# A change to a kernel

A Trainium2 kernel in raw Bass. Each change is traced through the code before it is run; then its result is given, and at the end why.

## The inputs

From the reference program:

~~~python
kernel_name = 'mk_gnn_resnorm_d4_gnn_r8_8be140'
~~~

The reference program's inputs, by name, type and shape:

~~~text
x: float32 [6250, 128]
src: int32 [106250]
dst: int32 [106250]
edge_attr_32: float32 [106250, 32]
edge_attr_50: float32 [106250, 50]
edge_weight: float32 [106250]
L0_gnn_Wq: float32 [8, 128, 16]
L0_gnn_bq: float32 [8, 16]
L0_gnn_Wk: float32 [8, 128, 16]
L0_gnn_bk: float32 [8, 16]
L0_gnn_Wv: float32 [8, 128, 16]
L0_gnn_bv: float32 [8, 16]
L0_gnn_We: float32 [8, 16]
L0_gnn_Wskip: float32 [8, 128, 16]
L0_gnn_bskip: float32 [8, 16]
L0_gnn_Wo: float32 [128, 128]
L0_gnn_bo: float32 [128]
L0_gnn_gamma: float32 [128]
L0_gnn_beta: float32 [128]
L1_gnn_W1: float32 [128, 288]
L1_gnn_b1: float32 [128]
L1_gnn_W2: float32 [128, 128]
L1_gnn_b2: float32 [128]
L1_gnn_Wu: float32 [128, 128]
L1_gnn_bu: float32 [128]
L1_gnn_gamma: float32 [128]
L1_gnn_beta: float32 [128]
L2_gnn_mlp_w0: float32 [128, 50]
L2_gnn_mlp_b0: float32 [128]
L2_gnn_mlp_w2: float32 [128, 128]
L2_gnn_mlp_b2: float32 [128]
L2_gnn_lin1_w: float32 [128, 128]
L2_gnn_lin2_w: float32 [128, 128]
L2_gnn_lin2_b: float32 [128]
L2_gnn_lin_w: float32 [128, 128]
L2_gnn_lin_b: float32 [128]
L3_gnn_W_in: float32 [128, 128]
L3_gnn_b_in: float32 [128]
L3_gnn_W_out: float32 [128, 128]
L3_gnn_b_out: float32 [128]
L3_gnn_w_ih: float32 [384, 256]
L3_gnn_w_hh: float32 [384, 128]
L3_gnn_b_ih: float32 [384]
L3_gnn_b_hh: float32 [384]
~~~

## The kernel

This version passes the check below. Parts that the changes do not touch are left out, as marked.

~~~python
from contextlib import ExitStack
import concourse.bass as bass
from concourse import mybir
F32 = mybir.dt.float32
I32 = mybir.dt.int32
BF16 = mybir.dt.bfloat16
ALU = mybir.AluOpType
ACT = mybir.ActivationFunctionType
AX_X = mybir.AxisListType.X
PE_ENGINE = mybir.EngineType.PE
DVE_ENGINE = mybir.EngineType.DVE
SP_ENGINE = mybir.EngineType.SP
ACT_ENGINE = mybir.EngineType.Activation
P = 128
N = 6250
E = 106250
F = 128
H = 8
D = F // H
A1, A2 = 32, 50
NB = -(-N // P)
NT = NB + 1
U = 4
R = 4
TILES = -(-(E // P + NB) // (U * R)) * U * R
BATCHES = TILES // U
# ... lines 27 to 41 left out
C_EX, C_EW, C_CNT, C_END = F, F + H, F + 2 * H, F + 2 * H + 1
# ... lines 43 to 47 left out
ACC0, ACC_N = 0, NT * C_END + 6
B1_0 = ACC_N
B1_N = 2 * H * 8 * P - ACC_N
B2_0 = B1_0 + B1_N
# ... lines 52 to 58 left out
LAG = 8
# ... lines 60 to 65 left out
BUCKET_ENDS = [(-(-(n + 1) * TILES // NB) - 1) // U for n in range(NB)]
BUCKET_AT = {k: n for n, k in enumerate(BUCKET_ENDS)}
assert BATCHES % CB == 0 and VALS > LAG and LINKS0 + TILES + CHUNKS * (CT + 1) <= QUERY0 and QUERY0 + NT * QW <= ARENA
def at_least(eng, sem, value, tick):
    if isinstance(value, int):
        if value > 0:
            eng.wait_ge(sem, value)
        return
    eng.wait_ge(sem, value)
    eng.sem_inc(tick, 1)
def rounds(eng, count, ring, step, peeled=1):
    for k in range(count):
        step(k, k // ring, k % ring)
def staggered(eng, count, ring, parts, peeled=2):
    def step(k, i, r):
        for lag, part in parts:
# ... lines 82 to 88 left out
def bias(c, name):
    a, b = BIASES[name]
    return c.bias_rows[:, a:b]
# ... lines 92 to 94 left out
    def semaphore(self, name):
        self.used.append(self.nc.alloc_semaphore(name=name))
        return self.used[-1]
# ... lines 98 to 101 left out
def arena(c, start, shape, dtype=F32):
# ... lines 103 to 116 left out
def over(ap, n):
    return ap.unsqueeze(1).broadcast_to([ap.shape[0], n, ap.shape[1]])
def stage_setup(nc, c, t, first_weights):
    with ExitStack() as ctx:
        sem = lambda n: c.semaphore(n)
        loaded, base, ready, cleared = sem("su_loaded"), sem("su_base"), sem("su_ready"), sem("su_cleared")
        ints, copied, weights = sem("su_ints"), sem("su_copied"), sem("su_weights")
        jint = ctx.enter_context(nc.sbuf_tensor("jint", [P, TILES], I32))
        pint = ctx.enter_context(nc.sbuf_tensor("pint", [P, 8], I32))
        loads = [(c.src_i, t["src"].rearrange("(p n) -> p n", p=P)),
                 (c.dst_i, t["dst"].rearrange("(p n) -> p n", p=P))]
# ... lines 128 to 141 left out
        block = ctx.enter_context(nc.Block())
# ... lines 143 to 169 left out
        def _(act):
            bias_steps(act, "s")
            act.wait_ge(loaded, 16 * (len(loads) + 2))
            act.activation(c.src_f, c.src_i, ACT.Copy).then_inc(copied, 1)
            act.activation(c.dst_f, c.dst_i, ACT.Copy).then_inc(copied, 1)
        @block.vector
        def _(dve):
            dve.memset(c.x[:, N // P:NT, :], 0.0).then_inc(cleared, 1)
            dve.memset(c.eps[:, :], LN_EPS).then_inc(cleared, 1)
            dve.wait_ge(ints, 2)
            dve.tensor_copy(c.j[:, :], jint[:, :]).then_inc(ready, 1)
            dve.tensor_copy(c.part[:, :], pint[:, 0:1]).then_inc(ready, 1)
            dve.wait_ge(ready, 2)
            dve.tensor_scalar(c.bounds[:, :], c.j[:, 0:NB], float(P), float(P), ALU.mult, ALU.add).then_inc(ready, 1)
            bias_steps(dve, "v")
def stage_lists(nc, c, t, q_full):
    with ExitStack() as ctx:
        sem = lambda n: c.semaphore(n)
        sb = lambda n, s, d: ctx.enter_context(nc.sbuf_tensor(n, s, d))
        pb = lambda n, s: ctx.enter_context(nc.psum_tensor(n, s, F32))
        v, m = sem("li_v"), sem("li_m")
        gathered, floats, stored = sem("li_gathered"), sem("li_floats"), sem("li_stored")
        small, tiles_i = sb("li_small", [P, 8], F32), sb("li_tiles", [P, 1], I32)
# ... lines 193 to 209 left out
        block = ctx.enter_context(nc.Block())
# ... lines 211 to 224 left out
                done(dve.tensor_tensor(by_we[:, :, :], q_full[:, at, 0:F], over(c.w["we"][:, :], PIECE), ALU.mult))
# ... lines 226 to 320 left out
        def _(pool):
            pool.wait_ge(v, V["columns"])
            for k in range(JC):
                pool.indirect_dma_start(fields_i[:, k, :, :].rearrange("p e f -> p (e f)"), None, c.edges,
                                        bass.IndirectOffsetOnAxis(cols_i[:, k:k + 1], 0)).then_inc(gathered, 16)
            pool.wait_ge(v, V["tooksrc"])
            gather_rows(pool, c, c.kv, c.kv_ring, c.kv_arrived, [], range(R))
        @block.sync
        def _(sp):
            sp.wait_ge(v, V["rows"])
            full, rest = TILES // P, TILES % P
            sp.dma_start(c.local_rows[0:full * P, :].rearrange("(k j) f -> j k f", j=P), rows_bf[:, 0:full, :]).then_inc(stored, 16)
            sp.dma_start(c.local_rows[full * P:TILES, :], rows_bf[0:rest, full, :]).then_inc(stored, 16)
            sp.wait_ge(v, V["breaks"])
            sp.dma_start(c.breaks[0:full * P, :].rearrange("(k j) f -> j k f", j=P), breaks[:, 0:full, :]).then_inc(stored, 16)
            sp.dma_start(c.breaks[full * P:TILES, :], breaks[0:rest, full, :]).then_inc(stored, 16)
            sp.wait_ge(stored, 64)
        @block.scalar
        def _(act):
            act.wait_ge(gathered, 16 * JC)
            for f in range(2):
                act.activation(fields[:, f, :, :], fields_i[:, :, :, f], ACT.Copy).then_inc(floats, 1)
            act.activation(fields[:, 2, :, :], fields_i[:, :, :, 2].bitcast(F32), ACT.Copy).then_inc(floats, 1)
# ... lines 344 to 395 left out
def sweep(nc, c, name, sources, products, vector=None, scalar=None, store=None, beside=None):
    with ExitStack() as ctx:
        sem = lambda n: c.semaphore(name + n)
# ... lines 399 to 406 left out
        ring = ctx.enter_context(nc.sbuf_tensor(name + "_ring", [P, G, 384], F32)) if store else None
        pt = ctx.enter_context(nc.psum_tensor(name + "_pt", [P, G, 512], F32))
        po = ctx.enter_context(nc.psum_tensor(name + "_po", [P, G, 512], F32))
        block = ctx.enter_context(nc.Block())
        @block.gpsimd
        def _(pool):
            def stage(k, i, q):
                at_least(pool, turned, k - G + 1, tick)
                for s, (src, m) in enumerate(sources):
                    pool.tensor_copy(fixed[:, q, s, 0:m], src(k)).then_inc(staged, 1)
            staggered(pool, NT, G, [(0, stage)])
# ... lines 418 to 455 left out
            def _(dve):
                def take(k, i, q):
                    at_least(dve, multiplied, k + 1, tick)
                    vector(dve, k, po[:, q, :]).then_inc(vec, 1)
                    if beside:
                        beside(dve, k)
                staggered(dve, NT, G, [(0, take)])
        if beside and not vector:
            @block.vector
            def _(dve):
                for k in range(NT):
                    beside(dve, k)
        if store:
            @block.sync
            def _(sp):
                def send(k, i, q):
                    at_least(sp, sca, n_sca * (k + 1), tick)
                    for dram, a, b in store(k):
                        sp.dma_start(dram, ring[:, q, a:b]).then_inc(stored[q], 16)
                staggered(sp, NT, G, [(0, send)])
                for q in range(G):
                    sp.wait_ge(stored[q], -(-(NT - q) // G) * 16 * n_store)
# ... lines 478 to 480 left out
        block = ctx.enter_context(nc.Block())
# ... lines 482 to 488 left out
        def _(dve):
            run(dve, "v")
        @block.scalar
        def _(act):
            run(act, "s")
# ... lines 494 to 498 left out
        block = ctx.enter_context(nc.Block())
# ... lines 500 to 509 left out
        def _(dve):
            run(dve, "v")
        @block.scalar
        def _(act):
            run(act, "s")
        if beside:
            @block.gpsimd
            def _(pool):
                for at in pieces:
                    beside(pool, at).then_inc(made, 1)
                run(pool, "p")
                if behind:
                    behind(pool)
# ... lines 523 to 535 left out
def norm_stage(nc, c, name, y, squares, small, first=(), affine=None, plus=None, behind=None):
# ... lines 537 to 539 left out
    gamma, beta = affine
# ... lines 541 to 543 left out
    ] + norm_steps(c, y, squares, small, c.x),
                beside=lambda pool, at: pool.tensor_tensor(plus[:, at, :], c.x[:, at, :], over(beta, PIECE), ALU.add), behind=behind)
# ... lines 546 to 553 left out
def gather_rows(pool, c, table, ring, arrived, freed, batches=range(BATCHES)):
    for k in batches:
        i, r = k // R, k % R
        for sem, per in freed:
# ... lines 558 to 561 left out
        for u in range(U):
            index = c.gather_i[:, k * U + u:k * U + u + 1]
# ... lines 564 to 570 left out
def bucket_in_turn(nc, c, n, engine):
    return nc.values_load_multi_w_load_instructions(
        c.order[:, n:n + 1], engines=(engine,), min_val=0, max_val=NB - 1,
        skip_runtime_bounds_check_because="the vector engine made them within these bounds")[1][0]
# ... lines 575 to 578 left out
def of_bucket(whole, at, a=0, b=None):
    return whole[:, bass.ds(at, 1), a:b if b else whole.shape[2]].rearrange("p one f -> p (one f)")
class Adds:
    def __init__(self, nc, dve, acc, buckets, psum, width, k, summed, added, tick):
        self.which = loaded_values(nc, buckets, k, DVE_ENGINE, NT - 1)
        self.dve, self.acc, self.psum, self.width, self.k, self.added, self.tick = dve, acc, psum, width, k, added, tick
        self.summed = summed
    def one(self, u):
        if u == 0:
            at_least(self.dve, self.summed, self.k + 1, self.tick)
        before = self.k * U + u
        if not isinstance(before, int) or before > 0:
            self.dve.wait_ge(self.added, before)
        to = self.acc[:, bass.ds(self.which[u], 1), 0:self.width].rearrange("p one f -> p (one f)")
        self.dve.tensor_tensor(to, to, self.psum[:, u, 0:self.width], ALU.add).then_inc(self.added, 1)
def between(make_adds, steps):
    adds = None
    for n in range(max(U, len(steps))):
# ... lines 597 to 599 left out
            adds = make_adds()
        if adds and n < U:
            adds.one(n)
# ... lines 603 to 609 stand in the diff
        pb = lambda n, s: ctx.enter_context(nc.psum_tensor("at_" + n, s, F32))
        acc, values = arena(c, ACC0, [NT, C_END]), arena(c, VALS0, [VALS, U, F])
        link = arena(c, LINKS0, [TILES], BF16)
# ... lines 613 to 615 left out
        ring, rows, hot_t = c.kv_ring, sb("rows", [P, R, U * P], BF16), sb("hot_t", [P, 2, U, P])
        prod, we, alpha = sb("prod", [P, 2, U, F]), sb("we", [P, 2, H, CT]), sb("alpha", [P, 2, H, CT])
        pen, run, top = sb("pen", [P, 2, P + 1]), sb("run", [P, P]), sb("top", [P, P])
        ex, hot, msg = sb("ex", [P, 2, H, CT]), sb("hot", [P, 2, U, P]), sb("msg", [P, 2, U, C_END])
        ends, state, state_back = sb("ends", [1, H, CT + 1]), sb("state", [1, H, CT + 1]), sb("state_back", [1, H, CT])
        pass_on, pass_back = sb("pass_on", [1, H, CT + 1]), sb("pass_back", [1, H, CT])
# ... lines 622 to 630 stand in the diff
        scored, turned, scanned, rowed, spread, walked, backed, carried = (sem(n) for n in ("scored", "turned", "scanned", "rowed", "spread", "walked", "backed", "carried"))
# ... lines 632 to 638 stand in the diff
            return s % CB, s // CB - 1
        @block.gpsimd
        def _(pool):
# ... lines 642 to 649 stand in the diff
                    n = k // CB
                    if n == 0:
                        sp.wait_ge(start, 4)
# ... lines 653 to 658 stand in the diff
                q = k % 2
                which = loaded_values(nc, c.bucket_d, k, PE_ENGINE, NT - 1)
                at_least(pe, hots_t, 2 * (k + 1), None)
                at_least(pe, weighed, k - 1, None)
                at_least(pe, producted, k - 1, None)
                for u in range(U):
                    ins = pe.matmul(pq[:, q, u, 0:QW], hot_t[:, q, u, :],
# ... lines 666 to 671 stand in the diff
                pe.transpose(p_row[0:1, R_LAST], from_last, c.ident[:, :])
                return pe.transpose(p_row[0:1, R_FIRST], from_first, c.ident[:, :])
            def turn_runs(n):
# ... lines 675 to 685 left out
            def rank_one(n):
# ... lines 687 to 690 left out
                pe.matmul(p_row[:, R_ACC], lhs, minus[0:1, :], start=False, stop=True).then_inc(ranked, 1)
            def total(k):
# ... lines 693 to 697 left out
                for u in range(U):
                    if u % 2 == 0:
                        at_least(pe, added, U * (k - 1) + u + 2, None)
# ... lines 701 to 710 stand in the diff
                    turn_runs(n)
                    turn_carries(n)
                if ph == 3 and 0 <= n < CHUNKS:
# ... lines 714 to 719 left out
        def _(act):
            act.preload_act_table_set("natural_log_exp_and_others")
            def turned_hot(k):
# ... lines 723 to 726 left out
                act.activation(to, rows[:, r, :], ACT.Abs, bias=c.part[:, 0:1], scale=-1.0).then_inc(hots_t, 1)
# ... lines 728 to 742 left out
            def exps(k):
# ... lines 744 to 746 left out
                act.activation(msg[:, k % 2, :, C_EX:C_EW], ex[:, n % 2, :, at:at + U].rearrange("p h u -> p u h"), ACT.Copy).then_inc(exs, 1)
            def spreads(n):
                heads = lambda ap: ap.unsqueeze(1).broadcast_to([1, H, ap.shape[1]])
# ... lines 750 to 752 left out
                act.activation(pass_back[0:1, :, :], heads(back[0:1, n, :]), ACT.Copy).then_inc(spread, 1)
                act.activation(pass_on[0:1, :, :], heads(through[0:1, n, 0:CT + 1]), ACT.Copy).then_inc(spread, 1)
            def carries(n):
                act.wait_ge(backed, n + 1)
                act.activation(carry[:, :], p_turn[:, T_CARRY:T_CARRY + 2], ACT.Copy).then_inc(carried, 1)
            def exponents(n):
# ... lines 759 to 761 left out
                act.activation(ex[:, n % 2, :, :].rearrange("p h t -> p (h t)"), alpha[:, n % 2, :, :].rearrange("p h t -> p (h t)"), ACT.Exp).then_inc(exped, 1)
                act.wait_ge(fallen, 3 * (n + 1))
# ... lines 764 to 769 stand in the diff
                    turned_hot(0)
                if 0 <= s - LAG < BATCHES:
                    edge_hot(s - LAG)
# ... lines 773 to 779 left out
                    spreads(n)
                if ph == 2 and 0 <= n < CHUNKS:
# ... lines 782 to 787 stand in the diff
            def prepare(ins):
                m[0] += 1
# ... lines 790 to 792 left out
            dve.memset(msg[:, :, :, C_CNT:C_END], 1.0).then_inc(start, 1)
# ... lines 794 to 869 left out
            def weigh(k):
                q, n, at = k % 2, k // CB, k % CB * U
                of = ex[:, n % 2, :, at:at + U].rearrange("p h u -> p u h")
# ... lines 873 to 875 left out
            def message(k):
                q, n, at = k % 2, k // CB, k % CB * U
                dve.wait_ge(valued, k + 1)
                dve.tensor_tensor(msg[:, q, :, 0:F].rearrange("p u (h d) -> p u h d", d=D),
                                  ex[:, n % 2, :, at:at + U].rearrange("p h u -> p u h").unsqueeze(3).broadcast_to([P, U, H, D]),
                                  values[:, k % VALS, :, :].rearrange("p u (h d) -> p u h d", d=D), ALU.mult).then_inc(messages, 1)
            def rescale(n, which):
# ... lines 883 to 885 left out
                dve.scalar_tensor_tensor(out=to, in0=p_row[:, R_ACC], scalar=1.0, in1=to, op0=ALU.add, op1=ALU.mult).then_inc(rescaled, 1)
            def add(k, u, which):
                if u % 2 == 0:
                    dve.wait_ge(summed, 2 * k + 1 + u // 2)
                if u == 0 and k % CB == 0:
                    dve.wait_ge(rescaled, k // CB + 1)
# ... lines 892 to 897 stand in the diff
                ka, km = s - LAG - 1, s - LAG
                adding = 0 <= ka < BATCHES
                which = loaded_values(nc, c.bucket_d, ka, DVE_ENGINE, NT - 1) if adding else None
# ... lines 901 to 923 left out
                    add(ka, 2, which[2])
                if 0 <= km < BATCHES:
# ... lines 926 to 932 stand in the diff
        sb = lambda n, s, d=F32: ctx.enter_context(nc.sbuf_tensor(name + n, s, d))
        pb = lambda n, s: ctx.enter_context(nc.psum_tensor(name + n, s, F32))
        ring = sb("ring", [P, R, U, F])
# ... lines 936 to 939 left out
        hots, summed, added, start, tick = (sem(n) for n in ("hots", "summed", "added", "start", "tick"))
# ... lines 941 to 946 left out
        if layer == 1:
# ... lines 948 to 955 left out
            sums, sums_t, plus, mid, y, t, z, x_new, x_t = (sb(n, [P, P]) for n in ("sums", "sums_t", "plus", "mid", "y", "t", "z", "x_new", "x_t"))
            keep = sb("keep", [P, 3, F])
            stat, mean, root = sb("stat", [P, 2, 6]), sb("mean", [P, 2, 2]), sb("root", [P, 2, 2])
            pn = pb("pn", [P, 4, 512])
            joined, summed_t, copied_t, updated, added_x, moments, rooted = (sem(n) for n in ("joined", "summed_t", "copied_t", "updated", "added_x", "moments", "rooted"))
            shifted, moments2, renewed, turned_x, copied_x, projected, kept, held = (
                sem(n) for n in ("shifted", "moments2", "renewed", "turned_x", "copied_x", "projected", "kept", "held"))
            row_sent = [sem(f"row_sent{n}") for n in range(3)]
        if layer == 2:
# ... lines 965 to 970 left out
            stat, mean, root = sb("stat", [P, 6]), sb("mean", [P, 2]), sb("root", [P, 2])
            joined, joined_t, copied_t, mixed, softened, rounded, turned_s, copied_s = (
                sem(n) for n in ("joined", "joined_t", "copied_t", "mixed", "softened", "rounded", "turned_s", "copied_s"))
# ... lines 974 to 982 left out
        block = ctx.enter_context(nc.Block())
# ... lines 984 to 986 left out
        def _(pool):
            gather_rows(pool, c, table, ring, arrived, [(freed, 1)])
            if layer == 1:
                by_tile, slots = arena(c, SPOTS0, [JC, P]), c.slots.rearrange("(e one) -> e one", one=1)
                pool.wait_ge(slotted, 16)
                for k in range(JC):
                    pool.indirect_dma_start(by_tile[:, k, :], None, slots, bass.IndirectOffsetOnAxis(c.cols_i[:, k:k + 1], 0)).then_inc(spotted, 16)
                pool.wait_ge(spotted, 16 * JC)
# ... lines 995 to 1060 left out
            def inverse_root(n, had, of, to, count):
                act.wait_ge(had, n + 1)
                act.activation(to[:, 0:1], of[:, 1:2], ACT.Ln, bias=c.eps[:, 0:1]).then_inc(rooted, 1)
                act.wait_ge(rooted, count + 1)
                act.activation(to[:, 1:2], to[:, 0:1], ACT.Exp, scale=-0.5).then_inc(rooted, 1)
# ... lines 1066 to 1170 left out
            def turn_nodes(k, i, r):
                n = BUCKET_AT.get(k)
                if n is None:
                    return
                pe.wait_ge(renewed, 2 * n + 1)
                at_least(pe, copied_x, n, None)
                pe.transpose(pn[:, 2, 0:P], x_new[:, :], c.ident[:, :]).then_inc(turned_x, 1)
            def project(k, i, r):
                n = BUCKET_AT.get(k)
                if n is None:
                    return
                pe.wait_ge(copied_x, n + 1)
                at_least(pe, kept, n, None)
                pe.matmul(pn[:, 3, 0:F], x_t[:, :], c.w["lin1"][:, :], start=True, stop=True).then_inc(projected, 1)
# ... lines 1185 to 1335 left out
                dve.tensor_tensor(plus[:, :], of_bucket(c.x, at), c.w["beta"][:, :], ALU.add).then_inc(added_x, 1)
# ... lines 1337 to 1347 left out
                dve.scalar_tensor_tensor(out=t[:, :], in0=y[:, :], scalar=mean[:, 0, 0:1], in1=c.w["gamma"][:, :], op0=ALU.subtract, op1=ALU.mult).then_inc(shifted, 1)
# ... lines 1349 to 1354 left out
            def renew_nodes(n):
                at = bucket_in_turn(nc, c, n, DVE_ENGINE)
                of, mv, rs = (z, mean[:, 1, :], root[:, 1, :]) if layer == 1 else (y, mean, root)
                dve.wait_ge(rooted, 4 * n + 4 if layer == 1 else 2 * n + 2)
                if layer == 1:
                    at_least(dve, turned_x, n, None)
                    dve.tensor_scalar(x_new[:, :], of[:, :], mv[:, 0:1], rs[:, 1:2], ALU.subtract, ALU.mult).then_inc(renewed, 1)
                dve.tensor_scalar(of_bucket(c.x, at), of[:, :], mv[:, 0:1], rs[:, 1:2], ALU.subtract, ALU.mult).then_inc(renewed, 1)
# ... lines 1363 to 1420 left out
def load_weights(nc, c, ctx, t, name, natural=(), rows=(), wide_rows=()):
    loaded = c.semaphore(name + "_weights")
    loads = []
# ... lines 1424 to 1426 left out
            tile = ctx.enter_context(nc.sbuf_tensor(name + "_" + attr, [P, src.shape[1]] if how else list(src.shape), F32))
            c.w[attr] = tile
            loads.append((tile[:, :], src.broadcast_to([P, src.shape[1]]) if how else src))
    with ExitStack() as inner:
        block = inner.enter_context(nc.Block())
        @block.sync
        def _(sp):
            for to, src in loads:
                sp.dma_start(to, src).then_inc(loaded, 16)
            sp.wait_ge(loaded, 16 * len(loads))
def tile_rows(table, k, a=0, b=None):
# ... lines 1438 to 1444 stand in the diff
            of = t["L0_" + n]
            c.w[n] = ctx.enter_context(nc.sbuf_tensor("l0_" + n, [P, of.shape[1]], F32))
            weights.append((c.w[n][:, :], of if of.shape[0] > 1 else of.broadcast_to([P, of.shape[1]])))
        stage_setup(nc, c, t, weights)
        c.kv_ring = ctx.enter_context(nc.sbuf_tensor("kv_ring", [P, R, U, 2 * F], F32))
        c.kv_arrived = [c.semaphore(f"kv_arrived{r}") for r in range(R)]
        q_full = arena(c, QUERY0, [NT, QW])
        c.query = q_full
        junk = arena(c, ACC0 + 4096, [CHUNK])
        counted = c.semaphore("counted")
        def keep(k):
            return [(tile_rows(c.kv3, k), 0, 2 * F), (tile_rows(c.skip, k), 2 * F, 3 * F)]
        sweep(nc, c, "qkv", [(lambda k: at_tile(c.x, k), P)],
              [(None, bias(c, "L0_bias4"), 0, 4 * F)] + [(0, w[:, :], n * F, (n + 1) * F) for n, w in enumerate((c.w["wq"], c.w["wk"], c.w["wv"], c.w["wskip"]))],
              scalar=[lambda e, k, po, ring: e.activation(ring[:, :], po[:, F:4 * F], ACT.Copy),
# ... lines 1460 to 1492 stand in the diff
        made, took, v, m = (c.semaphore("sl_" + n) for n in ("made", "took", "v", "m"))
        small, tiles_i = sb("small", [P, 8]), sb("tiles", [P, 1], I32)
# ... lines 1495 to 1499 left out
        block = ctx.enter_context(nc.Block())
        @block.tensor
        def _(pe):
            s = small[0:NB, :]
            pe.matmul(ps[0:NB, 0:1], c.src_counts[:, :], c.ones[:, 0:1], start=True, stop=True).then_inc(m, 1)
            pe.matmul(pw[:, 0:F], c.w["w2"][:, :], c.w["wu"][:, :], start=True, stop=True).then_inc(made, 1)
            pe.matmul(pw[:, F:2 * F], c.w["b2_col"][:, 0:1].broadcast_to([P, P]), c.w["wu"][:, :], start=True, stop=True).then_inc(made, 1)
# ... lines 1507 to 1517 left out
        def _(dve):
# ... lines 1519 to 1544 left out
            done(dve.tensor_scalar(slot0[:, :], c.ident[0:NB, 0:NB], s[:, 6:7], None, ALU.mult), SLOT0)
            for h in range(2):
                dve.wait_ge(m, 4 + h)
# ... lines 1548 to 1559 stand in the diff
            cleared, placed, masked = c.semaphore("l1_cleared"), c.semaphore("l1_placed"), c.semaphore("l1_masked")
            block = inner.enter_context(nc.Block())
            @block.gpsimd
            def _(pool):
                pool.affine_select(out=before[:, :], in_=c.ones[:, :], compare_op=ALU.is_gt, fill=0.0,
                                   base=0, pattern=[[1, P]], channel_multiplier=-1).then_inc(masked, 1)
                pool.affine_select(out=previous[:, :], in_=c.ones[:, :], compare_op=ALU.is_equal, fill=0.0,
                                   base=1, pattern=[[-1, P]], channel_multiplier=1).then_inc(masked, 1)
            @block.vector
            def _(dve):
# ... lines 1570 to 1586 stand in the diff
    acc, h1 = arena(c, ACC0, [NT, F]), arena(c, QUERY0, [NT, QW])[:, :, 0:F]
    stage_edges(nc, c, "e2_", c.rows, acc, c.bucket_d, c.local_d, layer=2, h1=h1)
def stage_rows_by_src(nc, c, p_in, p_out, gate_rows):
    with ExitStack() as ctx:
        sem = lambda n: c.semaphore("rs_" + n)
        sb = lambda n, s, d=F32: ctx.enter_context(nc.sbuf_tensor("rs_" + n, s, d))
# ... lines 1593 to 1603 left out
        block = ctx.enter_context(nc.Block())
# ... lines 1605 to 1694 left out
TURN, MIX, GUESS, BLEND, RENEW = 1, 2, 4, 6, 8
# ... lines 1696 to 1703 left out
def stage_gated(nc, c, fwd, rev, p_in, p_out, gate_rows, out):
    with ExitStack() as ctx:
        sem = lambda n: c.semaphore("gl_" + n)
        sb = lambda n, s, d=F32: ctx.enter_context(nc.sbuf_tensor("gl_" + n, s, d))
        pb = lambda n, s: ctx.enter_context(nc.psum_tensor("gl_" + n, s, F32))
# ... lines 1709 to 1713 left out
        stat, mean, root = sb("stat", [P, 6]), sb("mean", [P, 2, 2]), sb("root", [P, 2, 2])
# ... lines 1715 to 1717 left out
        start, counted, placed, turned, copied, mixed = (sem(n) for n in ("start", "counted", "placed", "turned", "copied", "mixed"))
        gated, guessed, tanhed, blended, centred, rooted, renewed, sent = (
            sem(n) for n in ("gated", "guessed", "tanhed", "blended", "centred", "rooted", "renewed", "sent"))
        block = ctx.enter_context(nc.Block())
        @block.gpsimd
        def _(pool):
            gather_rows(pool, c, c.table, ring_f, arrived_f, [(summed_f, 1)])
# ... lines 1725 to 1767 left out
            def inverse_root(n):
                act.wait_ge(centred, 2 * (n + 1))
                at_least(act, renewed, n - 1, None)
                act.preload_act_table_set("natural_log_exp_and_others")
                act.activation(root[:, n % 2, 0:1], mean[:, n % 2, 1:2], ACT.Ln, bias=c.eps[:, 0:1]).then_inc(rooted, 1)
                act.wait_ge(rooted, 2 * n + 1)
                act.activation(root[:, n % 2, 1:2], root[:, n % 2, 0:1], ACT.Exp, scale=-0.5).then_inc(rooted, 1)
# ... lines 1775 to 1799 left out
            def turn_nodes(n):
                pe.wait_ge(placed, 3 * (n + 1))
                at_least(pe, copied, 2 * n, None)
                for a in range(3):
                    pe.transpose(turn[:, a, :], fixed[:, a, :], c.ident[:, :])
                pe.transpose(turn[0:9, 3, :], flags[:, :], c.ident[:, :]).then_inc(turned, 1)
# ... lines 1806 to 1886 left out
            def renew_nodes(n):
                at = bucket_in_turn(nc, c, n, DVE_ENGINE)
                dve.wait_ge(rooted, 2 * (n + 1))
                at_least(dve, sent, 32 * n, None)
                dve.tensor_scalar(of_bucket(c.x, at), y[:, n % 2, :], mean[:, n % 2, 0:1], root[:, n % 2, 1:2], ALU.subtract, ALU.mult).then_inc(renewed, 1)
# ... lines 1892 to 1930 left out
def gnn_kernel(nc, t, out):
# ... lines 1932 to 1939 left out
    c.skip = scratch("skip", (NT, P, F))
    c.breaks = scratch("run_breaks", (TILES, P))
    c.src, c.edges = t["src"], t["edges"]
    c.table3 = scratch("table", (NT, P, F))
    c.table = c.table3.rearrange("t p f -> (t p) f")
# ... lines 1945 to 1947 left out
    with ExitStack() as ctx:
        sb = lambda ctx, name, shape, dt=F32: ctx.enter_context(nc.sbuf_tensor(name, shape, dt))
        c.arena = sb(ctx, "arena", [P, ARENA])
        c.x = sb(ctx, "nodes", [P, NT, F])
        c.ident, c.ones = sb(ctx, "ident", [P, P]), sb(ctx, "ones", [P, P])
        c.bias_rows, c.ones_bf = sb(ctx, "bias_rows", [65, BIAS_N], BF16), sb(ctx, "ones_bf", [65, P], BF16)
        c.eps = sb(ctx, "eps", [P, 1])
        c.j, c.part, c.bounds = sb(ctx, "j", [P, TILES]), sb(ctx, "part", [P, 1]), sb(ctx, "bounds", [P, NB])
# ... lines 1956 to 1958 left out
        c.key = sb(ctx, "key", [P, TILES])
        c.key_i = c.key[:, :].bitcast(I32)
# ... lines 1961 to 1967 stand in the diff
        with ExitStack() as early:
            c.src_f, c.dst_f = (arena(c, B1_0 + 4096 + n * CHUNK, [CHUNK]) for n in range(2))
# ... lines 1970 to 1980 stand in the diff
        gated_layer(nc, c, t, out)
def kernel(**inputs):
# ... lines 1983 to 1987 left out
    heads = lambda name: g[name].transpose(1, 0, 2).reshape(F, H * D)
    pad = EP - E
    at = {
        "x": g["x"],
        "src": np.concatenate([g["src"], np.full(pad, NOWHERE, g["src"].dtype)]),
        "dst": np.concatenate([g["dst"], np.full(pad, NOWHERE, g["dst"].dtype)]),
        "edge_attr_32": np.pad(g["edge_attr_32"].T, ((0, 0), (0, pad))),
        "edge_attr_50": np.pad(g["edge_attr_50"].T, ((0, 0), (0, pad))),
# ... lines 1996 to 2019 left out
~~~

## The check

Each version is built for the chip and then run in the instruction-level simulator with its race detector on. The run must end, and the outputs must be finite and agree with the reference within bounds. A version can fail by a data race, a semaphore race, a deadlock, NaN or inf, wrong values, a read of memory that it has not written, or a refusal by the build. The simulator fills memory that was never written with NaN and refuses most reads of bytes that still belong to an earlier tile.

## Change 1, to the kernel above

~~~diff
--- before.py
+++ after.py
@@ -603,7 +603,16 @@
 def load_local_rows(sp, c, rows, k, r, arrived):
     src = c.local_rows[bass.ds(k * U, U), :].rearrange("(one u) f -> one (u f)", one=1)
     sp.dma_start(rows[:, r, :], src.broadcast_to([P, U * P])).then_inc(arrived[r], 16)
-def stage_attention(nc, c):
+NODE_AT = [BUCKET_ENDS[n] + LAG + 1 for n in range(NB)]
+JOIN, TURNED, MIXED, FIRST, SECOND, RENEWED, AGAIN, PROJECTED = 1, 2, 3, 4, 5, 6, 7, 8
+NODE_READS = {TURNED: 1, MIXED: 1, AGAIN: 1, PROJECTED: 2}
+def node_due(s, lag):
+    return NODE_AT.index(s - lag) if s - lag in NODE_AT else None
+def node_reads_before(s):
+    return sum(reads for lag, reads in NODE_READS.items() for b in NODE_AT if b + lag < s)
+def node_groups_before(s):
+    return len({b + lag for lag in NODE_READS for b in NODE_AT if b + lag < s})
+def stage_attention(nc, c, t, small_weights):
     with ExitStack() as ctx:
         sem = lambda n: c.semaphore("at_" + n)
         sb = lambda n, s, d=F32: ctx.enter_context(nc.sbuf_tensor("at_" + n, s, d))
@@ -622,9 +631,18 @@
         carry_rows, carry = sb("carry_rows", [1, 2, H, CT]), sb("carry", [P, 2])
         low, fall, fac, minus = sb("low", [1, H]), sb("fall", [1, H]), sb("fac", [1, C_END]), sb("minus", [1, C_END])
         pq, pa = pb("pq", [P, 2, U, 256]), pb("pa", [P, U, 256])
-        p_turn, p_row = pb("p_turn", [P, 512]), pb("p_row", [P, 512])
-        T_IN, T_OUT, T_CARRY = slice(0, P), slice(P, 2 * P), 2 * P
-        R_ACC, R_LAST, R_FIRST = slice(0, C_END), slice(C_END, C_END + P), slice(C_END + P, C_END + 2 * P)
+        p_turn = p_row = pb("p_turn", [P, 512])
+        T_IN, T_OUT, T_CARRY = slice(0, P), slice(0, P), C_END
+        R_ACC, R_LAST, R_FIRST = slice(0, C_END), slice(C_END + 2, C_END + 2 + P), slice(C_END + 2 + P, C_END + 2 + 2 * P)
+        pn = pb("pn", [P, 4, P])
+        h, plus, z = sb("h", [P, F]), sb("plus", [P, F]), sb("z", [P, F])
+        den, skip = sb("den", [P, 2, H]), sb("skip", [P, 2, F])
+        h_t, y, x_t, rows_out = sb("h_t", [P, P]), sb("y", [P, F]), sb("x_t", [P, P]), sb("rows_out", [P, 2, F])
+        stat, mean, root = sb("stat", [P, 2, 6]), sb("mean", [P, 2, 2]), sb("root", [P, 2, 2])
+        joined, given, taken, skipped = sem("joined"), sem("given"), sem("taken"), [sem(f"skipped{q}") for q in range(2)]
+        moments, rooted, normed, renewed, weights = (sem(n) for n in ("moments", "rooted", "normed", "renewed", "weights"))
+        row_sent, denominated = [sem(f"row_sent{q}") for q in range(2)], sem("denominated")
+        counted = sem("counted")
         arrived, rows_in, pens_in = c.kv_arrived, [sem(f"rows{r}") for r in range(R)], [sem(f"pens{r}") for r in range(2)]
         hots_t, queried, producted, weighed, reduced = (sem(n) for n in ("hots_t", "queried", "producted", "weighed", "reduced"))
         lasts, linked, start, valued = (sem(n) for n in ("lasts", "linked", "start", "valued"))
@@ -632,7 +650,7 @@
         maxed, returned, shifted, fallen, exped = (sem(n) for n in ("maxed", "returned", "shifted", "fallen", "exped"))
         ranked, rescaled = sem("ranked"), sem("rescaled")
         hots, exs, ews, messages, summed, added = (sem(n) for n in ("hots", "exs", "ews", "messages", "summed", "added"))
-        SLOTS_N = BATCHES + LAG + 1
+        SLOTS_N = NODE_AT[-1] + PROJECTED + 1
         PREPARED = 11
         block = ctx.enter_context(nc.Block())
         def phase(s):
@@ -642,8 +660,26 @@
             gather_rows(pool, c, c.kv, ring, arrived, [(producted, 1), (valued, 1)], range(R, BATCHES))
         @block.sync
         def _(sp):
+            def load_skip(n):
+                at = bucket_in_turn(nc, c, n, SP_ENGINE)
+                at_least(sp, given, node_groups_before(NODE_AT[n - 2] + TURNED + 1) if n >= 2 else 0, None)
+                sp.dma_start(skip[:, n % 2, :], c.skip[bass.ds(at, 1), :, :].rearrange("one p f -> p (one f)")).then_inc(skipped[n % 2], 16)
+            def send_rows(n):
+                at = bucket_in_turn(nc, c, n, SP_ENGINE)
+                sp.wait_ge(taken, node_reads_before(NODE_AT[n] + PROJECTED + 1))
+                sp.dma_start(c.table3[bass.ds(at, 1), :, :].rearrange("one p f -> p (one f)"), rows_out[:, n % 2, :]).then_inc(row_sent[n % 2], 16)
             sp.dma_start(last, c.key[P - 1:P, :]).then_inc(lasts, 16)
-            for k in range(BATCHES):
+            for to, of in small_weights:
+                sp.dma_start(to, of).then_inc(weights, 16)
+            for k in range(SLOTS_N + 4):
+                n = node_due(k, -2)
+                if n is not None:
+                    load_skip(n)
+                n = node_due(k, PROJECTED + 4)
+                if n is not None:
+                    send_rows(n)
+                if k >= BATCHES:
+                    continue
                 at_least(sp, hots_t, 2 * (k - R + 1), None)
                 load_local_rows(sp, c, rows, k, k % R, rows_in)
                 if k % CB == 0:
@@ -653,6 +689,8 @@
                     at_least(sp, maxed, 2 * (n - 1), None)
                     breaks = c.breaks[n * CT:(n + 1) * CT, :].unsqueeze(0).broadcast_to([H, CT, P])
                     sp.dma_start(pen[:, n % 2, 0:P], breaks).then_inc(pens_in[n % 2], 16)
+            for q in range(2):
+                sp.wait_ge(row_sent[q], 16 * len(range(q, NB, 2)))
         @block.tensor
         def _(pe):
             def query(k):
@@ -666,6 +704,7 @@
                                     c.query[:, bass.ds(which[u], 1), :].rearrange("p one f -> p (one f)"), start=True, stop=True)
                 ins.then_inc(queried, 1)
             def turn_scores(n):
+                at_least(pe, rescaled, n, None)
                 pe.wait_ge(scored, n + 1)
                 pe.transpose(p_turn[:, T_IN], alpha[:, n % 2, :, :].rearrange("p h t -> p (h t)"), c.ident[:, :]).then_inc(turned, 1)
             def turn_ends(from_last, from_first):
@@ -701,10 +740,43 @@
                     ins = pe.matmul(pa[:, u, 0:C_END], hot[:, q, u, :], msg[:, q, u, :], start=True, stop=True)
                     if u % 2:
                         ins.then_inc(summed, 1)
+            def of_nodes(n):
+                return of_bucket(c.x, bucket_in_turn(nc, c, n, PE_ENGINE))
+            def turn_heads(n):
+                pe.wait_ge(joined, n + 1)
+                pe.wait_ge(skipped[n % 2], 16 * (n // 2 + 1))
+                pe.matmul(pn[:, 0, :], h[:, :], c.ident[:, :], start=True, stop=False)
+                return pe.matmul(pn[:, 0, :], skip[:, n % 2, :], c.ident[:, :], start=False, stop=True)
+            def mix_heads(n):
+                of = of_nodes(n)
+                pe.matmul(pn[:, 1, :], c.ones_bf[:, :], bias(c, "L0_bo"), start=True, stop=False)
+                pe.matmul(pn[:, 1, :], h_t[:, :], c.w["wo"][:, :], start=False, stop=False)
+                return pe.matmul(pn[:, 1, :], c.ident[:, :], of, start=False, stop=True)
+            def turn_nodes(n):
+                of = of_nodes(n)
+                pe.wait_ge(renewed, n + 1)
+                return pe.matmul(pn[:, 2, :], of, c.ident[:, :], start=True, stop=True)
+            def project(n):
+                if n == 0:
+                    pe.wait_ge(weights, 16 * len(small_weights))
+                pe.matmul(pn[:, 0, :], x_t[:, :], c.w["w1s"][:, :], start=True, stop=True)
+                pe.matmul(pn[:, 3, :], c.ones_bf[:, :], bias(c, "L1_b1"), start=True, stop=False)
+                return pe.matmul(pn[:, 3, :], x_t[:, :], c.w["w1d"][:, :], start=False, stop=True)
+            def node_sums(s):
+                ins = None
+                for lag, part in ((TURNED, turn_heads), (MIXED, mix_heads), (AGAIN, turn_nodes), (PROJECTED, project)):
+                    n = node_due(s, lag)
+                    if n is not None:
+                        if ins is None:
+                            at_least(pe, taken, node_reads_before(s), None)
+                        ins = part(n)
+                if ins is not None:
+                    ins.then_inc(given, 1)
             for s in range(SLOTS_N):
                 ph, n = phase(s)
                 if s < BATCHES:
                     query(s)
+                node_sums(s)
                 if ph == 1 and 0 <= n < CHUNKS:
                     turn_scores(n)
                 if ph == 2 and 0 <= n < CHUNKS:
@@ -764,6 +836,31 @@
                 at_least(act, ranked, n, None)
                 act.activation(fac[0:1, 0:F].rearrange("p (h d) -> p h d", d=D), fall[0:1, :].unsqueeze(2).broadcast_to([1, H, D]), ACT.Exp).then_inc(exped, 1)
                 act.activation(fac[0:1, C_EX:C_CNT].rearrange("p (w h) -> p w h", h=H), fall[0:1, :].unsqueeze(1).broadcast_to([1, 2, H]), ACT.Exp).then_inc(exped, 1)
+            def inverse_root(n, w):
+                act.wait_ge(moments, 2 * n + w + 1)
+                act.activation(root[:, w, 0:1], mean[:, w, 1:2], ACT.Ln, bias=c.eps[:, 0:1]).then_inc(rooted, 1)
+                act.wait_ge(rooted, 4 * n + 2 * w + 1)
+                act.activation(root[:, w, 1:2], root[:, w, 0:1], ACT.Exp, scale=-0.5).then_inc(rooted, 1)
+            def take_nodes(s):
+                due = [node_due(s, lag) for lag in (TURNED, MIXED, AGAIN, PROJECTED)]
+                if any(n is not None for n in due):
+                    act.wait_ge(given, node_groups_before(s + 1))
+                if due[0] is not None:
+                    act.activation(h_t[:, :], pn[:, 0, :], ACT.Copy).then_inc(taken, 1)
+                if due[1] is not None:
+                    at_least(act, normed, 5 * due[1], None)
+                    act.activation(y[:, :], pn[:, 1, :], ACT.Copy).then_inc(taken, 1)
+                if due[2] is not None:
+                    act.activation(x_t[:, :], pn[:, 2, :], ACT.Copy).then_inc(taken, 1)
+                n = due[3]
+                if n is not None:
+                    at = bucket_in_turn(nc, c, n, ACT_ENGINE)
+                    at_least(act, row_sent[n % 2], 16 * (n // 2), None)
+                    act.activation(rows_out[:, n % 2, :], pn[:, 0, :], ACT.Copy).then_inc(taken, 1)
+                    act.activation(of_bucket(c.query, at, 0, F), pn[:, 3, :], ACT.Copy).then_inc(taken, 1)
+                for lag, w in ((FIRST, 0), (SECOND, 1)):
+                    if node_due(s, lag) is not None:
+                        inverse_root(node_due(s, lag), w)
             for s in range(SLOTS_N):
                 ph, n = phase(s)
                 if s == 0:
@@ -782,6 +879,7 @@
                     carries(n)
                 if ph == 3 and 0 <= n < CHUNKS:
                     exponents(n)
+                take_nodes(s)
         @block.vector
         def _(dve):
             m = [0]
@@ -892,6 +990,40 @@
                 at_least(dve, added, k * U + u, None)
                 to = acc[:, bass.ds(which, 1), :].rearrange("p one f -> p (one f)")
                 dve.tensor_tensor(to, to, pa[:, u, 0:C_END], ALU.add).then_inc(added, 1)
+            def join_heads(n):
+                at = bucket_in_turn(nc, c, n, DVE_ENGINE)
+                dve.wait_ge(added, U * (BUCKET_ENDS[n] + 1))
+                at_least(dve, given, node_groups_before(NODE_AT[n - 1] + TURNED + 1) if n else 0, None)
+                spread = lambda a: a.unsqueeze(2).broadcast_to([P, H, D])
+                by_head = h[:, :].rearrange("p (h d) -> p h d", d=D)
+                dve.tensor_scalar(den[:, 0, :], of_bucket(acc, at, C_EX, C_EW), 1e-16, None, ALU.max).then_inc(denominated, 1)
+                dve.tensor_tensor(by_head, spread(of_bucket(acc, at, C_EW, C_CNT)), c.w["we"][:, :].rearrange("p (h d) -> p h d", d=D), ALU.mult).then_inc(denominated, 1)
+                dve.wait_ge(denominated, 4 * n + 1)
+                dve.reciprocal(den[:, 1, :], den[:, 0, :]).then_inc(denominated, 1)
+                dve.wait_ge(denominated, 4 * n + 2)
+                dve.tensor_tensor(h[:, :], h[:, :], of_bucket(acc, at, 0, F), ALU.add).then_inc(denominated, 1)
+                dve.wait_ge(denominated, 4 * n + 4)
+                dve.tensor_tensor(by_head, by_head, spread(den[:, 1, :]), ALU.mult).then_inc(joined, 1)
+            def first_norm(n):
+                at = bucket_in_turn(nc, c, n, DVE_ENGINE)
+                dve.tensor_tensor(plus[:, :], of_bucket(c.x, at), c.w["beta"][:, :], ALU.add).then_inc(normed, 1)
+                dve.wait_ge(taken, node_reads_before(NODE_AT[n] + MIXED + 1))
+                dve.bn_stats(stat[:, 0, :], y[:, :]).then_inc(normed, 1)
+                dve.wait_ge(normed, 5 * n + 2)
+                dve.bn_aggr(mean[:, 0, :], stat[:, 0, :]).then_inc(moments, 1)
+            def second_norm(n):
+                dve.wait_ge(rooted, 4 * n + 2)
+                dve.scalar_tensor_tensor(out=z[:, :], in0=y[:, :], scalar=mean[:, 0, 0:1], in1=c.w["gamma"][:, :], op0=ALU.subtract, op1=ALU.mult).then_inc(normed, 1)
+                dve.wait_ge(normed, 5 * n + 3)
+                dve.scalar_tensor_tensor(out=z[:, :], in0=z[:, :], scalar=root[:, 0, 1:2], in1=plus[:, :], op0=ALU.mult, op1=ALU.add).then_inc(normed, 1)
+                dve.wait_ge(normed, 5 * n + 4)
+                dve.bn_stats(stat[:, 1, :], z[:, :]).then_inc(normed, 1)
+                dve.wait_ge(normed, 5 * n + 5)
+                dve.bn_aggr(mean[:, 1, :], stat[:, 1, :]).then_inc(moments, 1)
+            def renew_nodes(n):
+                at = bucket_in_turn(nc, c, n, DVE_ENGINE)
+                dve.wait_ge(rooted, 4 * n + 4)
+                dve.tensor_scalar(of_bucket(c.x, at), z[:, :], mean[:, 1, 0:1], root[:, 1, 1:2], ALU.subtract, ALU.mult).then_inc(renewed, 1)
             for s in range(SLOTS_N):
                 ph, n = phase(s)
                 chain = 0 <= n < CHUNKS
@@ -926,7 +1058,11 @@
                     message(km)
                 if adding:
                     add(ka, 3, which[3])
+                for lag, part in ((RENEWED, renew_nodes), (SECOND, second_norm), (FIRST, first_norm), (JOIN, join_heads)):
+                    if node_due(s, lag) is not None:
+                        part(node_due(s, lag))
             dve.wait_ge(added, BATCHES * U)
+            dve.tensor_copy(c.count[:, :], acc[:, :, C_CNT]).then_inc(counted, 1)
 def stage_edges(nc, c, name, table, acc, buckets, local, layer, h1, next_rows=None):
     with ExitStack() as ctx:
         sem = lambda n: c.semaphore(name + n)
@@ -1438,7 +1574,7 @@
     return table[bass.ds(k, 1), :, a:b if b else table.shape[2]].rearrange("one p f -> p (one f)")
 def at_tile(whole, k, a=0, b=None):
     return whole[:, bass.ds(k, 1), a:b if b else whole.shape[2]].rearrange("p one f -> p (one f)")
-def attention_layer(nc, c, t, small):
+def attention_layer(nc, c, t):
     with ExitStack() as ctx:
         weights = []
         for n in ("wq", "wk", "wv", "wskip", "wo", "we", "gamma", "beta"):
@@ -1460,33 +1596,11 @@
                       lambda e, k, po, ring: e.activation(at_tile(q_full, k, 0, F), po[:, 0:F], ACT.Copy, scale=1.0 / D ** 0.5)],
               store=keep, beside=lambda dve, k: count_sources(c, dve, junk, counted, k))
         stage_lists(nc, c, t, q_full)
-        stage_attention(nc, c)
-        load_whole(nc, c, arena(c, B2_0, [NT, F]), c.skip, "skip")
-        acc, heads, y = arena(c, ACC0, [NT, C_END]), arena(c, B1_0, [NT, F]), arena(c, B2_0, [NT, F])
-        by_head = heads.rearrange("p t (h d) -> p t h d", d=D)
-        den = acc[:, :, C_EX:C_EW]
-        spread = lambda a: a.unsqueeze(3).broadcast_to([P, NT, H, D])
-        vector_scalar_stage(nc, c, "heads", [
-            ("v", lambda e: e.tensor_copy(c.count[:, :], acc[:, :, C_CNT])),
-            ("v", lambda e: e.tensor_scalar(den, den, 1e-16, None, ALU.max)),
-            ("v", lambda e: e.reciprocal(den, den)),
-            ("v", lambda e: e.tensor_copy(by_head, spread(acc[:, :, C_EW:C_CNT]))),
-            ("v", lambda e: e.tensor_tensor(heads, heads, over(c.w["we"][:, :], NT), ALU.mult)),
-            ("v", lambda e: e.tensor_tensor(heads, heads, acc[:, :, 0:F], ALU.add)),
-            ("v", lambda e: e.tensor_tensor(by_head, by_head, spread(den), ALU.mult)),
-            ("v", lambda e: e.tensor_tensor(heads, heads, y, ALU.add)),
-        ])
-        sweep(nc, c, "wo", [(lambda k: at_tile(heads, k), P)], [(None, bias(c, "L0_bo"), 0, F), (0, c.w["wo"][:, :], 0, F)],
-              vector=lambda e, k, po: e.tensor_tensor(at_tile(y, k), po[:, 0:F], at_tile(c.x, k), ALU.add))
-        norm_stage(nc, c, "norm0", y, heads, small, affine=(c.w["gamma"][:, :], c.w["beta"][:, :]), plus=arena(c, ACC0, [NT, F]))
-def load_whole(nc, c, to, table, name):
-    with ExitStack() as ctx:
-        loaded = c.semaphore(name + "_loaded")
-        block = ctx.enter_context(nc.Block())
-        @block.sync
-        def _(sp):
-            sp.dma_start(to, table.rearrange("t p f -> p t f")).then_inc(loaded, 16)
-            sp.wait_ge(loaded, 16)
+        small_weights = []
+        for n, held in (("w1s", "wq"), ("w1d", "wk")):
+            c.w[n] = c.w[held]
+            small_weights.append((c.w[n][:, :], t["L1_" + n]))
+        stage_attention(nc, c, t, small_weights)
 def stage_src_lists(nc, c, before, previous, w_both, b_both):
     with ExitStack() as ctx:
         sb = lambda n, s, d=F32: ctx.enter_context(nc.sbuf_tensor("sl_" + n, s, d))
@@ -1548,12 +1662,18 @@
                 done(dve.tensor_copy(c.bucket_s[:, h * half:(h + 1) * half], psb[64:65, h, 0:half]))
             dve.wait_ge(m, 6)
             done(dve.tensor_scalar(c.base[:, :], ps[:, 64:64 + NB], -1.0, None, ALU.add))
-def edge_mlp_layer(nc, c, t, small):
+def edge_mlp_layer(nc, c, t):
     with ExitStack() as ctx:
-        load_weights(nc, c, ctx, t, "l1", natural=[(n, "L1_" + n) for n in ("w1s", "w1d", "w2", "b2_col", "wu")],
-                     wide_rows=[("gamma", "L1_gamma"), ("beta", "L1_beta")])
         acc, full = arena(c, ACC0, [NT, F]), arena(c, QUERY0, [NT, QW])[:, :, 0:F]
         c.by_dst = full
+        loads = []
+        for layer, names, spread in (("L2", ("mlp_w0", "mlp_b0", "mlp_w2", "lin1", "lin2", "lin"), False),
+                                     ("L1", ("w2", "b2_col", "wu"), False), ("L1", ("gamma", "beta"), True)):
+            for n in names:
+                of = t[layer + "_" + n]
+                c.w[n] = (c.middle if layer == "L2" else ctx).enter_context(
+                    nc.sbuf_tensor(layer + "_" + n + "_held", [P if spread else of.shape[0], of.shape[1]], F32))
+                loads.append((c.w[n][:, :], of.broadcast_to([P, of.shape[1]]) if spread else of))
         c.w["w1e_by_tile"] = ctx.enter_context(nc.sbuf_tensor("l1_w1e_by_tile", [P, U * F], F32))
         before, previous = (ctx.enter_context(nc.sbuf_tensor("l1_" + n, [P, P], F32)) for n in ("before", "previous"))
         with ExitStack() as inner:
@@ -1570,17 +1690,14 @@
                 dve.memset(c.w["w1e_by_tile"][:, :], 0.0).then_inc(cleared, 1)
             @block.sync
             def _(sp):
+                for to, of in loads:
+                    sp.dma_start(to, of).then_inc(placed, 16)
                 sp.wait_ge(cleared, 1)
                 for u in range(U):
                     sp.dma_start(c.w["w1e_by_tile"][u * A1:(u + 1) * A1, u * F:(u + 1) * F], t["L1_w1e"]).then_inc(placed, 16)
-                sp.wait_ge(placed, 16 * U)
+                sp.wait_ge(placed, 16 * (U + len(loads)))
         w_both = c.w["w_both"] = ctx.enter_context(nc.sbuf_tensor("l1_both", [P, F], F32))
         b_both = c.w["b_both"] = ctx.enter_context(nc.sbuf_tensor("l1_b_both", [P, F], F32))
-        sweep(nc, c, "l1in", [(lambda k: at_tile(c.x, k), P)],
-              [(0, c.w["w1s"][:, :], 0, F), (0, c.w["w1d"][:, :], F, 2 * F), (None, bias(c, "L1_b1"), F, 2 * F)],
-              vector=lambda e, k, po: e.tensor_copy(at_tile(full, k), po[:, F:2 * F]),
-              scalar=[lambda e, k, po, ring: e.activation(ring[:, 0:F], po[:, 0:F], ACT.Copy)],
-              store=lambda k: [(tile_rows(c.table3, k), 0, F)])
         stage_src_lists(nc, c, before, previous, w_both, b_both)
         stage_edges(nc, c, "e1_", c.table, acc, c.bucket_d, c.local_d, layer=1, h1=full, next_rows=c.rows3)
 def filter_layer(nc, c):
@@ -1961,7 +2078,6 @@
         c.count = sb(ctx, "count", [P, NT])
         c.base = sb(ctx, "base", [P, NB])
         c.src_counts = sb(ctx, "src_counts", [P, NB])
-        small = sb(ctx, "small", [P, 2, NT])
         ints = sb(ctx, "ints", [P, TILES], I32)
         c.bucket_d, c.edge0, c.bucket_s, c.order = ints[0:1, :], ints[32:33, :], ints[64:65, :], ints[96:97, 0:NB]
         c.order_whole = ints[96:97, NB:2 * NB]
@@ -1970,11 +2086,11 @@
             c.before, c.previous = sb(early, "before", [P, P]), sb(early, "previous", [P, P])
             c.full, c.open = (sb(early, n, [P, NB]) for n in ("dst_full", "dst_open"))
             c.src_i, c.dst_i = arena(c, ACC0 + 2048, [CHUNK], I32), arena(c, ACC0 + 2048 + CHUNK, [CHUNK], I32)
-            attention_layer(nc, c, t, small)
+            attention_layer(nc, c, t)
         c.clear_semaphores()
         with ExitStack() as middle:
-            load_weights(nc, c, middle, t, "l2", natural=[(n, "L2_" + n) for n in ("mlp_w0", "mlp_b0", "mlp_w2", "lin1", "lin2", "lin")])
-            edge_mlp_layer(nc, c, t, small)
+            c.middle = middle
+            edge_mlp_layer(nc, c, t)
             c.clear_semaphores()
             filter_layer(nc, c)
         c.clear_semaphores()
~~~

### Trace

1. The hunks in order:
- Constants `NODE_AT` and the lags 1 to 8, with helpers counting reads and groups.
- `p_turn = p_row`, one bank with new column slices. New `pn` [P,4,128], new SBUF tiles `h` to `root`, and about fifteen new semaphores.
- `SLOTS_N` becomes `NODE_AT[-1] + PROJECTED + 1`.
- SP: skip loads, row stores, weight loads.
- PE: a `rescaled` wait in `turn_scores`, and `node_sums`.
- ACT: `take_nodes`, `inverse_root`.
- DVE: `join_heads`, two norms, `renew_nodes`, the count copy.
- The whole-array heads, wo, norm0 and l1in stages go. Weights load elsewhere, and `small` goes.

2. Numbers. E//P = 830, NB = 49, TILES = 880, BATCHES = 220. `BUCKET_ENDS[0]` = 17//4 = 4, so `NODE_AT[0]` = 13. The last is 219 + 9 = 228. Gaps between entries are 4 or 5, and over two entries 8 or 9. SLOTS_N = 237, and SP's loop runs to 240, exactly 228 + 12, so the last `send_rows` runs.

3. PSUM space. `pq` takes 2·4·256·4 = 8192 B, four banks. `pa` takes two, `p_turn` one, `pn` 2048 B, one: eight in all. C_END = 145, so R_LAST is 147:275, R_FIRST 275:403, T_CARRY 145:147. All lie within 512 columns.

4. Does the merged bank collide? T_IN, T_OUT and R_ACC now overlap. `rescale` reads R_ACC on DVE. The next writer, `turn_scores(n)`, has `at_least(pe, rescaled, n, None)`, so rescale(n-1) is finished. Inside a chunk, scan, ends, walk, carry and exponent form a chain (`scored`, `turned`, `scanned`, `rowed`, `spread`, `walked`, `backed`, `carried`). Many of its waits stand in omitted lines. The printed part shows no unguarded pair.

5. Could that wait deadlock? H·CT = 128 would make CT = 16 and CB = 4. add(4n) runs in DVE slot 4n+9 and already waits for rescale(n). turn_scores(n+1) is in PE slot 4n+9. A cycle needs DVE to await that turn before issuing rescale(n). The position of the rescale call is left out, so no cycle is shown.

6. Does `pn[:, 0, :]` get two writers in one slot? `turn_heads` (lag 2) and `project` (lag 8) both use it, needing a distance of 6 between entries. Distances are 4, 5, 8, 9, so never. Across slots PE waits `taken` at `node_reads_before(s)`, every earlier ACT read. `start=True` clears the bank's bits, as the Trainium skill's PSUM page states, but each group is finished before the next begins. ACT waits `given` through this slot, incremented on the last matmul; matmuls complete in program order.

7. `join_heads(n)`, slot NODE_AT+1. It waits `added` at U·(BUCKET_ENDS+1); for n=0 that is 20, and add(4) ran in slot 13 against the join in 14. `denominated` goes max 1, product 2, reciprocal 3, add 4; the waits 1, 2, 4 cover den, h, then both. `h` is rewritten only after `given` for turn_heads(n-1). The algebra (ew·we + acc)/den + skip matches the removed list.

8. Norms. `normed` takes five per node: plus, stats, two fused ops, stats. Waits 5n+2, 5n+3, 5n+4, 5n+5 match. `moments` is 2n+1 then 2n+2; `rooted` is 4n+1 to 4n+4. With a gap of 4, SECOND(n) is at +5 and FIRST(n+1) at +8, so the order holds. ACT overwrites `y` only at normed ≥ 5n, all of node n-1. `root[:,1]` is rewritten by ACT after `given` for AGAIN(n-1), which PE issues after `renewed`. Closed.

9. Cross-engine cycles among node parts. DVE first_norm at lag 4 waits reads through lag 3; with gap 4 that includes AGAIN(n-1), which needs `renewed` from lag 6 of n-1, lag 2 here: earlier. ACT's inverse_root at lag 4 awaits DVE at the end of that slot, and DVE there needs only ACT's earlier work. No cycle.

10. SP. load_skip(n) at NODE_AT[n]-2 waits a PE group in slot NODE_AT[n-2]+2, at least four slots earlier. `skipped[q]` target 16·(n//2+1) is full completion, one load in flight per slot. send_rows waits `taken` through lag 8 and runs at lag 12; ACT reuses `rows_out` after `row_sent` 16·(n//2). The tail waits 16·25 and 16·24, right for 49 buckets.

11. Does ACT overwrite `c.query` while PE still queries that bucket? Its last query is in batch BUCKET_ENDS[n] or before; the write follows `given` of slot +17, issued later on PE. For `c.x`, renew follows rooted, moments, taken, given, so mix_heads has read the old row.

12. Is anything now unwritten? The old l1in sweep wrote NT = 50 tiles of `table3`; only 49 are written now. Would padded edges gather tile 49? `NOWHERE` and the index lines are left out. Layer 1's printed projection likewise runs once per `BUCKET_AT` entry, 49 of them, for the table layer 2 gathers, which suggests no source index reaches tile 49 but does not prove it. Query tile 49 keeps the finite q values. `c.x` tile 49 keeps its memset zeros.

13. Weights. `w1s` and `w1d` load into the wq and wk tiles, idle since the qkv sweep, and PE waits `weights` 32. The layer 2 tensors go on `c.middle` before any tensor of `ctx`, so release stays last-in first-out. `placed` counts U + len(loads). Ln and Exp are in the preloaded set, as the ScalarE page lists. The new tiles add roughly 5.3 KiB per partition; the total cannot be formed from the printed lines.

14. Weighing. No printed line yields a certain fault. The riskiest new access is the shared p_turn/p_row bank, closed by `at_least(pe, rescaled, n, None)` plus the chunk's chain. Next is tile 49 of the table. Forecast: the version runs to the end with the right values.

Verdict before the run: it passes the check (chance of passing: 74 in 100).

### Result

The version was refused by the build.

~~~text
AssertionError: a register-held lhsT / LDWEIGHTS address is not supported with float32 operands
  line 694, in stage_attention: @block.tensor
  line 779, in _: node_sums(s)
  line 772, in node_sums: ins = part(n)
  line 758, in turn_nodes: return pe.matmul(pn[:, 2, :], of, c.ident[:, :], start=True, stop=True)
~~~

## Trying a fix

The build refuses a float32 matmul whose stationary operand has a register-held address. The traceback ends in `turn_nodes`, called by `node_sums`: its `lhsT` is `of`, a slice of `c.x` chosen by the bucket number that `bucket_in_turn` loads into a register. The change wrote that new line. `mix_heads` and `query` also use register-held slices, but as the moving operand, and the build got past them; the other new stationary tiles have fixed addresses.

A repair must give PE the renewed rows at a fixed address. `z` can hold them: `renew_nodes` normalises it in place, then copies it to `c.x`. `renewed` thus counts two per node, and PE waits for 2n+1. No new tile is needed: `first_norm(n+1)` already waits on `taken` through slot NODE_AT[n+1]+3, at least NODE_AT[n]+7, before `second_norm(n+1)` rewrites `z`.

~~~diff
--- before.py
+++ after.py
@@ -754,7 +754,6 @@
                 return pe.matmul(pn[:, 1, :], c.ident[:, :], of, start=False, stop=True)
             def turn_nodes(n):
-                of = of_nodes(n)
-                pe.wait_ge(renewed, n + 1)
-                return pe.matmul(pn[:, 2, :], of, c.ident[:, :], start=True, stop=True)
+                pe.wait_ge(renewed, 2 * n + 1)
+                return pe.matmul(pn[:, 2, :], z[:, :], c.ident[:, :], start=True, stop=True)
             def project(n):
                 if n == 0:
@@ -1024,5 +1023,7 @@
                 at = bucket_in_turn(nc, c, n, DVE_ENGINE)
                 dve.wait_ge(rooted, 4 * n + 4)
-                dve.tensor_scalar(of_bucket(c.x, at), z[:, :], mean[:, 1, 0:1], root[:, 1, 1:2], ALU.subtract, ALU.mult).then_inc(renewed, 1)
+                dve.tensor_scalar(z[:, :], z[:, :], mean[:, 1, 0:1], root[:, 1, 1:2], ALU.subtract, ALU.mult).then_inc(renewed, 1)
+                dve.wait_ge(renewed, 2 * n + 1)
+                dve.tensor_copy(of_bucket(c.x, at), z[:, :]).then_inc(renewed, 1)
             for s in range(SLOTS_N):
                 ph, n = phase(s)
~~~

Both operands of the refused matmul now have fixed addresses, and the product is still the transpose of the renewed rows. The copy waits for the in-place write, and the next write of `z` follows PE's read through `given` and `taken`. No space is added. What remains is what the build had not reached: the later weight tiles, the SBUF total, tile 49 of the table, and races in the shared bank. These weigh more than the patch itself. Chance of passing: 70 in 100.

The patched version passed the check.

The run confirms that the build accepts the fixed address and that the simulated outputs agree with the reference; the patched version was not run on a chip. The patch cures the fault for the check. The fused node stages and the slot order stay. The price is one more DVE instruction and one wait per node. The printed layer 1 code shows another form: a separate `x_new` and two `tensor_scalar` writes, which would take one more tile.

## Why change 1 failed

The rule is a limit of the builder: a float32 matmul may take a register-held slice as its moving operand, but not as its stationary one. In the removed "l1in" sweep, GpSimd first copied the `c.x` tile given by `src(k)` into `fixed`, and the printed `rounds` counts `k` as a Python integer. The fused stage instead picks the `c.x` tile by the bucket number that `bucket_in_turn` loads into a register, and `turn_nodes` handed that slice straight to PE as `lhsT`.

On a chip. The build refuses this version, so no program exists and nothing reaches a chip.

The trace in hindsight. No step tested the operands of `turn_nodes` for legality. Step 6 counted writers of `pn`. Step 11 treated the `c.x` slice only as a matter of ordering. It was assumed without a check that a register-addressed F32 slice may stand on either side of a matmul.

The printed code gave cause to look. Among the printed matmuls, `query` and `mix_heads` put their dynamic slice in rhs, and `turn_nodes` alone puts it in lhsT. The layer 1 `turn_nodes` transposes a fixed `x_new[:, :]`, while `renew_nodes` writes `x_new` and `of_bucket(c.x, at)` separately.

Step 13's "roughly 5.3 KiB" is slightly off: the new tiles listed in the diff of `stage_attention` add 5264 bytes per partition, about 5.1 KiB. This has no part in the failure. Step 14's "No printed line yields a certain fault" falls with the missed operand. Its two named risks, the shared bank and tile 49 of the table, did not fail the check in the patched version.

To carry over. When a change adds a float32 matmul whose operand is sliced at a register-held index, check which side it is on: this build refused it as lhsT, while it went past the same kind of slice as rhs.
